# A change to a kernel

A Trainium2 kernel in Tile for eight cores. Each change is traced through the code before it is run; then its result is given, and at the end why.

## The inputs

From the reference program:

~~~python
kernel_name = 'mk_adaln_d1_jaxref_r8_361d2b'
~~~

The reference program's inputs, by name, type and shape, before any split over the cores:

~~~text
L0_attn_x: bfloat16 [2, 1024, 256]
L0_attn_wq: bfloat16 [256, 2048]
L0_attn_bq: bfloat16 [2048]
L0_attn_wkv: bfloat16 [256, 1024]
L0_attn_bkv: bfloat16 [1024]
L0_attn_wo: bfloat16 [2048, 256]
L0_ffn_gate_w: bfloat16 [8, 256]
L0_ffn_expert_w: bfloat16 [8, 256, 256]
L0_ffn_expert_b: bfloat16 [8, 256]
L0_c: bfloat16 [2, 256]
L0_wmod: bfloat16 [256, 1536]
~~~

## The kernel

This version passes the check below.

~~~python
import ml_dtypes
import numpy as np
import concourse.bass as bass
from concourse import mybir
BF = mybir.dt.bfloat16
F32 = mybir.dt.float32
ALU = mybir.AluOpType
ACT = mybir.ActivationFunctionType
T = 1024
E = 256
D = 128
NH = 4
SCALE = float(1.0 / np.sqrt(128.0))
EPS = 1e-5
RL_MIN = 1e-30
RL_MAX = 1e30
def input_shard_spec():
    grp = ("core_b", "hbm")
    return {
        "L0_attn_x": ("core_a", None, None),
        "L0_attn_wq": (None, grp),
        "L0_attn_bq": (grp,),
        "L0_attn_wkv": (None, grp),
        "L0_attn_bkv": (grp,),
        "L0_attn_wo": (grp, None),
        "L0_ffn_expert_w": (("core_a", "core_b", "hbm"), None, None),
    }
def _bf(a):
    return np.ascontiguousarray(a, dtype=np.float32).astype(ml_dtypes.bfloat16)
def _pe_t():
    pos = np.arange(T, dtype=np.float32)[:, None]
    i = np.arange(0, D, 2, dtype=np.float32)
    inv_freq = np.exp(-(np.log(np.float32(10000.0)) * i / np.float32(D))).astype(np.float32)
    ang = pos * inv_freq
    pe = np.zeros((T, D), dtype=np.float32)
    pe[:, 0::2] = np.sin(ang)
    pe[:, 1::2] = np.cos(ang)
    return _bf(pe.T)
def _sel():
    s = np.zeros((5, 128, 128), dtype=np.float32)
    for q in range(128):
        s[4, q, (q % 8) * 16 + q // 8] = 1.0
    for t in range(4):
        for k in range(128):
            b, i = k // 64, k % 16
            s[t, k, b * 64 + t * 16 + i] = 1.0
    return _bf(s.transpose(1, 0, 2))
def kernel(tc, ins, outs):
    nc = tc.nc
    x = ins["L0_attn_x"]
    wq, bq = ins["L0_attn_wq"], ins["L0_attn_bq"]
    wkv, bkv = ins["L0_attn_wkv"], ins["L0_attn_bkv"]
    wo = ins["L0_attn_wo"]
    gate_w, ew, eb = ins["L0_ffn_gate_w"], ins["L0_ffn_expert_w"], ins["L0_ffn_expert_b"]
    c, wmod = ins["L0_c"], ins["L0_wmod"]
    out = outs[0]
    pe_d = nc.inline_tensor(_pe_t(), name="pe_t")
    sel_d = nc.inline_tensor(_sel(), name="sel_t")
    with (
        tc.sbuf_pool(name="const", bufs=1) as cp,
        tc.sbuf_pool(name="work", bufs=2) as wp,
        tc.sbuf_pool(name="pp", bufs=14) as pp,
        tc.psum_pool(name="psS", bufs=3) as psS,
        tc.psum_pool(name="psO", bufs=1) as psO,
        tc.psum_pool(name="psM", bufs=2) as psM,
    ):
        V, S, P, G = nc.vector, nc.scalar, nc.tensor, nc.gpsimd
        x_sb = cp.tile([128, 8, E], BF, name="x_sb")
        x_res = cp.tile([128, 8, E], BF, name="x_res")
        c3 = cp.tile([3, E], BF, name="c3")
        wmod_sb = cp.tile([128, 2, 6 * E], BF, name="wmod_sb")
        wkv_sb = cp.tile([128, 2, 256], BF, name="wkv_sb")
        wq_sb = cp.tile([128, 2, 512], BF, name="wq_sb")
        peT = cp.tile([128, T], BF, name="peT")
        b6 = cp.tile([6, D], BF, name="b6")
        ew_sb = cp.tile([128, 2, E], BF, name="ew_sb")
        wo_sb = cp.tile([128, NH, E], BF, name="wo_sb")
        gw_sb = cp.tile([8, E], BF, name="gw_sb")
        eb_sb = cp.tile([8, E], BF, name="eb_sb")
        sel = cp.tile([128, 5, 128], BF, name="sel")
        ident = cp.tile([128, 128], BF, name="ident")
        ones_bf = cp.tile([128, 128], BF, name="ones_bf")
        eps_t = cp.tile([128, 1], F32, name="eps_t")
        warm = cp.tile([128, 512], BF, name="warm")
        s6 = cp.tile([128, 2, 8], BF, name="s6")
        sg = cp.tile([128, 2, 4], F32, name="sg")
        modT = cp.tile([128, 16, 4], F32, name="modT")
        ca1 = cp.tile([128, 2], F32, name="ca1")
        gT = cp.tile([128, 2, 2, 4], F32, name="gT")
        gc1 = cp.tile([128, 2, 2, 4], F32, name="gc1")
        gc2 = cp.tile([128, 2, 2, 4], F32, name="gc2")
        hT = [cp.tile([128, T], BF, name=f"hT{k}") for k in range(2)]
        mv = cp.tile([128, 8, 2], F32, name="mv")
        rstd = cp.tile([128, 8], F32, name="rstd")
        xn = cp.tile([128, 8, E], BF, name="xn")
        bT = cp.tile([128, 8], F32, name="bT")
        KT = cp.tile([128, T], BF, name="KT")
        QT = cp.tile([128, NH, T], BF, name="QT")
        rla = cp.tile([128, 8, NH], F32, name="rla")
        Va = cp.tile([128, 8, 130], BF, name="Va")
        wo_ga = cp.tile([128, NH, E], BF, name="wo_ga")
        gaR = cp.tile([128, E], BF, name="gaR")
        gwT = cp.tile([128, 2, 8], BF, name="gwT")
        gbR = cp.tile([128, E], F32, name="gbR")
        cbR = cp.tile([128, E], F32, name="cbR")
        sbR = cp.tile([128, E], F32, name="sbR")
        WeT = cp.tile([128, 8, 2, E], BF, name="WeT")
        ewT = cp.tile([128, 2, E], BF, name="ewT")
        PIECES = ((0, 4), (4, 3), (7, 1))
        pay = [cp.tile([128, n * E + 2 * (q == 7)], BF, name=f"pay{q}") for q, n in PIECES]
        rcv = [cp.tile([128, n * E + 2 * (q == 7)], BF, name=f"rcv{q}") for q, n in PIECES]
        fin = [cp.tile([128, 8, E], BF, name=f"fin{p}") for p in range(2)]
        mine = [cp.tile([128, E], BF, name=f"mine{p}") for p in range(2)]
        rcv_s = [cp.tile([128, 4 * E], BF, name=f"rcv_s{p}") for p in range(2)]
        fin_s = [cp.tile([128, 8, E], BF, name=f"fin_s{p}") for p in range(2)]
        mine_s = [cp.tile([128, E], BF, name=f"mine_s{p}") for p in range(2)]
        xb = x[0, :, :].rearrange("(n p) e -> p n e", p=128)
        wmod_r = wmod[:, :].rearrange("(k p) n -> p k n", p=128)
        with tc.collective(
            replica_groups=[list(range(8))],
            shared_outs=[WeT[:]] + [t[:] for t in rcv + fin + rcv_s + fin_s],
            sems=11,
        ) as cc, tc.manual_schedule():
            def all_gather(dst, src, sem):
                inc = cc.remote_dma_broadcast_einops(dst, src, remote_sem=sem, repeat="R p f -> S p R f")
                cc.wait_inc(sem, inc, acquire=[dst])
            def all_to_all(dst, src, sem):
                inc = cc.remote_dma_broadcast_einops(dst, src, remote_sem=sem, rearrange="R (S i) f -> S (R i) f")
                cc.wait_inc(sem, inc, acquire=[dst])
            S.preload_act_table_set("natural_log_exp_and_others")
            pid = nc.scalar.partition_id()
            nc.sync.dma_start(out=x_sb[:, 0:2, :], in_=xb[:, 0:2, :])
            nc.sync.dma_start(out=c3[1:3, :], in_=c[:, :])
            nc.sync.dma_start(out=x_sb[:, 2:4, :], in_=xb[:, 2:4, :])
            nc.scalar.dma_start(out=c3[0:1, :], in_=c[bass.ds(pid // 4, 1), :])
            nc.sync.dma_start(out=wmod_sb[:, :, 0:512], in_=wmod_r[:, :, 0:512])
            nc.sync.dma_start(out=wkv_sb[:], in_=wkv[:, :].rearrange("(k p) n -> p k n", p=128))
            nc.sync.dma_start(out=wq_sb[:], in_=wq[:, :].rearrange("(k p) n -> p k n", p=128))
            nc.sync.dma_start(out=peT[:, 0:512], in_=pe_d[:, 0:512])
            nc.sync.dma_start(out=x_sb[:, 4:8, :], in_=xb[:, 4:8, :])
            nc.sync.dma_start(out=wmod_sb[:, :, 512:768], in_=wmod_r[:, :, 512:768])
            nc.sync.dma_start(out=wo_sb[:], in_=wo[:, :].rearrange("(h p) n -> p h n", p=128))
            nc.sync.dma_start(out=peT[:, 512:1024], in_=pe_d[:, 512:1024])
            nc.sync.dma_start(out=sel[:], in_=sel_d[:])
            nc.sync.dma_start(out=ew_sb[:], in_=ew[0, :, :].rearrange("(k p) d -> p k d", p=128))
            nc.sync.dma_start(out=wmod_sb[:, :, 768:1536], in_=wmod_r[:, :, 768:1536])
            for n in range(8):
                nc.sync.dma_start(
                    out=x_res[:, n, :], in_=x[0, n * 128 : (n + 1) * 128, :].rearrange("(i s) e -> s i e", s=8)
                )
            G.memset(ones_bf[:], 1.0)
            G.memset(eps_t[:], EPS)
            G.affine_select(
                out=ident[:], in_=ones_bf[:], pattern=[[1, 128]], compare_op=ALU.is_equal, fill=0.0, base=0,
                channel_multiplier=-1,
            )
            nc.gpsimd.dma_start(out=b6[0:4, :], in_=bq[:].rearrange("(h p) -> h p", p=128))
            nc.gpsimd.dma_start(out=b6[4:6, :], in_=bkv[:].rearrange("(o p) -> o p", o=2))
            G.memset(Va[:, :, 128:130], 1.0)
            nc.gpsimd.dma_start(out=gw_sb[:], in_=gate_w[:, :])
            nc.gpsimd.dma_start(out=eb_sb[:], in_=eb[:, :])
            def warm_up(n, pool=psM, tag="m"):
                pw = pool.tile([128, 512], F32, tag=tag, name="ps_warm")
                for _ in range(n):
                    P.matmul(pw[:], lhsT=warm[:, 0:128], rhs=warm[:], start=True, stop=True)
            def mod_matmuls(lo, hi, pool=psM, tag="m"):
                psm = pool.tile([128, 512], F32, tag=tag, name="ps_mod")
                for ch in range(lo, hi):
                    for k in range(2):
                        P.matmul(
                            psm[:, (ch - lo) * 8 : (ch - lo) * 8 + 6],
                            lhsT=wmod_sb[:, k, ch * 128 : (ch + 1) * 128],
                            rhs=s6[:, k, 0:6],
                            start=(k == 0),
                            stop=(k == 1),
                        )
                v = psm[:, 0 : (hi - lo) * 8].rearrange("p (n c) -> p n c", c=8)
                hi_t = cp.tile([128, 8, 4], F32, name=f"modhi{lo}")
                V.tensor_copy(hi_t[:, 0 : hi - lo, 0:3], v[:, :, 0:3])
                return v, hi_t
            def mod_finish(lo, hi, v, hi_t):
                V.tensor_tensor(modT[:, lo:hi, 0:3], hi_t[:, 0 : hi - lo, 0:3], v[:, :, 3:6], ALU.add)
            reps = {}
            def rep_of(name, src, own=False):
                reps[name] = []
                for k in range(2):
                    t = cp.tile([128, 128], BF, name=f"rep_{name}{k}")
                    if own:
                        G.tensor_copy(t[:], src[:, k, 0:1].broadcast_to([128, 128]))
                    else:
                        G.tensor_copy(
                            t[:].rearrange("p (b m) -> p b m", b=2),
                            src[:, k, 1:3].unsqueeze(2).broadcast_to([128, 2, 64]),
                        )
                    reps[name].append(t)
            def row_of(name):
                psr = psM.tile([128, 512], F32, tag="m", name="ps_row")
                for k in range(2):
                    P.matmul(
                        psr[:, k * 128 : (k + 1) * 128], lhsT=reps[name][k][:], rhs=ident[:], start=True, stop=True
                    )
                return psr[:, 0:E]
            def stats(ns):
                sts = []
                for n in ns:
                    st = wp.tile([128, 6], F32, tag="st", bufs=4, name="st")
                    V.bn_stats(st[:], x_sb[:, n, :])
                    sts.append(st)
                for n, st in zip(ns, sts):
                    V.bn_aggr(mv[:, n, :], st[:])
            def rstd_of(dst, var):
                t1 = wp.tile([128, 8], F32, tag="lnv", name="lnv")
                n = dst.shape[1]
                S.activation(t1[:, 0:n], var, ACT.Ln, bias=eps_t[:])
                S.activation(dst, t1[:, 0:n], ACT.Exp, scale=-0.5)
            def normalise(n):
                V.tensor_scalar(
                    xn[:, n, :], x_sb[:, n, :], mv[:, n, 0:1], rstd[:, n : n + 1], ALU.subtract, ALU.mult
                )
            pst = {}
            def ln_transposes(n):
                hh = n // 4
                if n % 4 == 0:
                    for k in range(2):
                        pst[k] = psM.tile([128, 512], BF, tag="m", name=f"ps_t{k}")
                for k in range(2):
                    P.transpose(
                        pst[k][:, (n % 4) * 128 : (n % 4) * 128 + 128], xn[:, n, k * 128 : (k + 1) * 128], ident[:]
                    )
            def hT_evac(hh):
                cs = slice(hh * 512, (hh + 1) * 512)
                V.tensor_scalar(hT[0][:, cs], pst[0][:], ca1[:, 0:1], modT[:, 0, 0:1], ALU.mult, ALU.add)
                S.activation(hT[1][:, cs], pst[1][:], ACT.Identity, bias=modT[:, 1, 0:1], scale=ca1[:, 1:2])
            def evac_bias_pe(dst, ps, bias, cs, add):
                if add:
                    qb = wp.tile([128, 512], BF, tag="qb", bufs=3, name="qb")
                    S.activation(qb[:], ps[:], ACT.Identity, bias=bias)
                    eng = V if add == "dve" else G
                    return lambda: eng.tensor_tensor(dst, qb[:], peT[:, cs], ALU.add)
                V.scalar_tensor_tensor(dst, ps[:], bias, peT[:, cs], ALU.add, ALU.add)
                return lambda: None
            def k_proj(hh, add=None):
                cs = slice(hh * 512, (hh + 1) * 512)
                psk = psM.tile([128, 512], F32, tag="m", name="ps_k")
                for k in range(2):
                    P.matmul(psk[:], lhsT=wkv_sb[:, k, 0:128], rhs=hT[k][:, cs], start=(k == 0), stop=(k == 1))
                return evac_bias_pe(KT[:, cs], psk, bT[:, 4:5], cs, add)
            def q_proj(hh, h, add=None, pool=psS, tag="S"):
                cs = slice(hh * 512, (hh + 1) * 512)
                psq = pool.tile([128, 512], F32, tag=tag, name="ps_q")
                for k in range(2):
                    P.matmul(
                        psq[:], lhsT=wq_sb[:, k, h * 128 : (h + 1) * 128], rhs=hT[k][:, cs],
                        start=(k == 0), stop=(k == 1),
                    )
                return evac_bias_pe(QT[:, h, cs], psq, bT[:, h : h + 1], cs, add)
            def v_proj(hh):
                psv = psM.tile([128, 4, 128], F32, tag="m", name="ps_v")
                for n in range(4):
                    for k in range(2):
                        P.matmul(
                            psv[:, n, :],
                            lhsT=hT[k][:, hh * 512 + n * 128 : hh * 512 + (n + 1) * 128],
                            rhs=wkv_sb[:, k, 128:256],
                            start=(k == 0),
                            stop=(k == 1),
                        )
                S.copy(Va[:, hh * 4 : hh * 4 + 4, 0:128], psv[:])
            pts = {}
            acc_o = {}
            def s_unit(qt, kb):
                pss = psS.tile([128, 512], F32, tag="S", name="ps_s")
                P.matmul(
                    pss[:], lhsT=KT[:, kb * 128 : (kb + 1) * 128], rhs=QT[:, :, qt * 128 : (qt + 1) * 128],
                    start=True, stop=True,
                )
                pt = pp.tile([128, 512], BF, tag="P", name="pt")
                S.activation(pt[:], pss[:], ACT.Exp, scale=SCALE)
                if kb == qt:
                    dv = pt[:].rearrange("p (h q) -> p h q", h=NH)
                    G.affine_select(
                        out=dv, in_=dv, pattern=[[0, NH], [1, 128]], compare_op=ALU.is_ge, fill=0.0, base=0,
                        channel_multiplier=-1,
                    )
                pts[(qt, kb)] = pt
            def pv_unit(qt, kb, first, last):
                if first:
                    acc_o[0] = psO.tile([128, 512], F32, tag="oA", name="ps_oA")
                    acc_o[1] = psO.tile([128, 512], F32, tag="oB", name="ps_oB")
                pt = pts.pop((qt, kb))
                for h in range(NH):
                    P.matmul(
                        acc_o[h // 2][:, (h % 2) * 129 : (h % 2) * 129 + 129],
                        lhsT=pt[:, h * 128 : (h + 1) * 128],
                        rhs=Va[:, kb, 0:129],
                        start=(first and h % 2 == 0),
                        stop=last,
                        skip_group_check=True,
                    )
            at_of, aT_of = {}, {}
            def o_evac(qt, split=False):
                at, rls, ovs = [], [], []
                for i in range(2):
                    ov = acc_o[i][:, 0:258].rearrange("p (h c) -> p h c", h=2)
                    rl = rla[:, qt, 2 * i : 2 * i + 2]
                    V.reciprocal(rl, ov[:, :, 128])
                    rls.append(rl)
                    ovs.append(ov)
                for i in range(2):
                    t = wp.tile([128, 2, 128], BF, tag=f"at{i}", name="at")
                    if split and i == 1:
                        for h in range(2):
                            S.mul(t[:, h, :], ovs[i][:, h, 0:128], rls[i][:, h : h + 1])
                    else:
                        V.tensor_tensor(
                            t[:], ovs[i][:, :, 0:128], rls[i].unsqueeze(2).broadcast_to([128, 2, 128]), ALU.mult
                        )
                    at.append(t)
                at_of[qt] = at
            def o_transposes(qt, split=False):
                at = at_of.pop(qt)
                aT = [wp.tile([128, 2, 128], BF, tag=f"aT{i}", bufs=4, name="aT") for i in range(2)]
                if split:
                    for i in range(2):
                        psa = psM.tile([128, 2, 128], BF, tag="m", name="ps_at")
                        for h in range(2):
                            P.transpose(psa[:, h, :], at[i][:, h, :], sel[:, 4, :])
                        if i == 0:
                            V.tensor_scalar(aT[i][:], psa[:], bT[:, 5:6], None, ALU.add)
                        else:
                            S.activation(aT[i][:], psa[:], ACT.Identity, bias=bT[:, 5:6])
                else:
                    psa = psM.tile([128, NH, 128], BF, tag="m", name="ps_at")
                    for h in range(NH):
                        P.transpose(psa[:, h, :], at[h // 2][:, h % 2, :], sel[:, 4, :])
                    for i in range(2):
                        V.tensor_scalar(aT[i][:], psa[:, 2 * i : 2 * i + 2, :], bT[:, 5:6], None, ALU.add)
                aT_of[qt] = aT
            def out_proj(qt):
                aT = aT_of.pop(qt)
                piece = 0 if qt < 4 else 1 if qt < 7 else 2
                q0 = PIECES[piece][0]
                psp = psM.tile([128, 512], F32, tag="m", name="ps_p")
                for h in range(NH):
                    P.matmul(
                        psp[:, 0:E], lhsT=aT[h // 2][:, h % 2, :], rhs=wo_ga[:, h, :],
                        start=(h == 0), stop=(h == NH - 1),
                    )
                V.scalar_tensor_tensor(
                    pay[piece][:, (qt - q0) * E : (qt - q0 + 1) * E], x_res[:, qt, :], 0.25, psp[:, 0:E],
                    ALU.mult, ALU.add,
                )
            WOVEN, TAIL, SLOW = range(3)
            def moe(p, mode, src, mine, fin, sems):
                tail = mode == TAIL
                ps1 = psM.tile([128, 512], F32, tag="m", name="ps_x1")
                for t in range(4):
                    if tail and t == 3:
                        warm_up(1, psS, "S")
                    P.matmul(ps1[:, 0:E], lhsT=sel[:, t, :], rhs=src[t], start=(t == 0), stop=(t == 3))
                yield
                if tail:
                    warm_up(7, psS, "S")
                st = wp.tile([128, 6], F32, tag="st", bufs=4, name="st2")
                V.bn_stats(st[:], ps1[:, 0:E])
                mv2 = wp.tile([128, 2], F32, tag="mv2", name="mv2")
                V.bn_aggr(mv2[:], st[:])
                yield
                rs2 = wp.tile([128, 1], F32, tag="rs2", name="rs2")
                rstd_of(rs2[:], mv2[:, 1:2])
                xc = wp.tile([128, E], F32, tag="xc", name="xc")
                V.scalar_tensor_tensor(xc[:], ps1[:, 0:E], mv2[:, 0:1], cbR[:], ALU.subtract, ALU.mult)
                yield
                x1 = wp.tile([128, E], F32, tag="x1", name="x1")
                S.copy(x1[:], ps1[:, 0:E])
                h2 = wp.tile([128, E], BF, tag="h2", name="h2")
                V.scalar_tensor_tensor(h2[:], xc[:], rs2[:], sbR[:], ALU.mult, ALU.add)
                yield
                h2T = []
                for k in range(2):
                    pst2 = psM.tile([128, 128], BF, tag="m", name="ps_h2")
                    P.transpose(pst2[:], h2[:, k * 128 : (k + 1) * 128], ident[:])
                    t = wp.tile([128, 128], BF, tag=f"h2T{k}", name=f"h2T{k}")
                    if k == 0:
                        V.tensor_copy(t[:], pst2[:])
                    else:
                        S.copy(t[:], pst2[:])
                    h2T.append(t)
                yield
                psg = psM.tile([128, 512], F32, tag="m", name="ps_g")
                for k in range(2):
                    P.matmul(psg[:, 0:8], lhsT=h2T[k][:], rhs=gwT[:, k, :], start=(k == 0), stop=(k == 1))
                def y_mm(j):
                    if mode == WOVEN and j % 2 == 0:
                        psy = psO.tile([128, 512], F32, tag="acc", name="ps_y")
                    elif mode == WOVEN:
                        psy = psM.tile([128, 512], F32, tag="m", name="ps_y")
                    elif tail and j == 3:
                        psy = psO.tile([128, 512], F32, tag="oA", name="ps_y")
                    else:
                        psy = psS.tile([128, 512], F32, tag="S", name="ps_y")
                    for k in range(2):
                        P.matmul(
                            psy[:], lhsT=h2T[k][:], rhs=WeT[:, 2 * j : 2 * j + 2, k, :],
                            start=(k == 0), stop=(k == 1),
                        )
                    return psy
                psy = {}
                if tail:
                    for j in range(4):
                        psy[j] = y_mm(j)
                else:
                    psy[0] = y_mm(0)
                yield
                lg = wp.tile([128, 8], F32, tag="lg", name="lg")
                V.tensor_copy(lg[:], psg[:, 0:8])
                mx = wp.tile([128, 8], F32, tag="mx", name="mx")
                V.max(mx[:], lg[:])
                nm = wp.tile([128, 1], F32, tag="nm", name="nm")
                V.tensor_scalar(nm[:], mx[:, 0:1], -1.0, None, ALU.mult)
                ee = wp.tile([128, 8], F32, tag="ee", name="ee")
                S.activation(ee[:], lg[:], ACT.Exp, bias=nm[:])
                yield
                ww = wp.tile([128, 8], F32, tag="ww", name="ww")
                sm = wp.tile([128, 1], F32, tag="sm", name="sm")
                V.scalar_tensor_tensor(ww[:], lg[:], mx[:, 1:2], ee[:], ALU.is_ge, ALU.mult, accum_out=sm[:])
                wb = wp.tile([128, 8], BF, tag="wb", name="wb")
                G.tensor_copy(wb[:], ww[:])
                psw = psM.tile([128, 128], BF, tag="m", name="ps_w")
                wT = wp.tile([8, 128], BF, tag="wT", name="wT")
                t1 = wp.tile([128, E], F32, tag="t1", name="t1")
                if tail:
                    ys = [wp.tile([128, 2, E], BF, tag=f"ys{j}", name=f"ys{j}") for j in range(4)]
                    psb = psO.tile([128, 512], F32, tag="acc", name="ps_acc")
                    P.transpose(psw[0:8, :], wb[:], ident[:])
                    for j in range(4):
                        for i in range(2):
                            e = 2 * j + i
                            y = psy[j][:, i * E : (i + 1) * E]
                            if j % 2 == 0:
                                V.tensor_scalar(ys[j][:, i, :], y, ww[:, e : e + 1], None, ALU.mult)
                            else:
                                S.mul(ys[j][:, i, :], y, ww[:, e : e + 1])
                    V.tensor_copy(wT[:], psw[0:8, :])
                    V.reciprocal(sm[:], sm[:])
                    order = [(0, 0), (1, 0), (0, 1), (1, 1), (2, 0), (3, 0), (2, 1), (3, 1)]
                    for n, (j, i) in enumerate(order):
                        if n == 7:
                            P.matmul(psb[:, 0:E], lhsT=wT[:], rhs=eb_sb[:], start=False, stop=False)
                        P.matmul(psb[:, 0:E], lhsT=ident[:], rhs=ys[j][:, i, :], start=(n == 0), stop=(n == 7))
                    V.tensor_tensor(t1[:], psb[:, 0:E], gbR[:], ALU.mult)
                else:
                    acc = wp.tile([128, E], F32, tag="acc", name="acc")
                    def y_add(j):
                        for i in range(2):
                            e = 2 * j + i
                            y = psy[j][:, i * E : (i + 1) * E]
                            if e == 0:
                                V.tensor_scalar(acc[:], y, ww[:, 0:1], None, ALU.mult)
                            else:
                                V.scalar_tensor_tensor(acc[:], y, ww[:, e : e + 1], acc[:], ALU.mult, ALU.add)
                    y_add(0)
                    yield
                    P.transpose(psw[0:8, :], wb[:], ident[:])
                    V.tensor_copy(wT[:], psw[0:8, :])
                    psy[1] = y_mm(1)
                    y_add(1)
                    yield
                    psy[2] = y_mm(2)
                    y_add(2)
                    yield
                    psy[3] = y_mm(3)
                    yield
                    y_add(3)
                    V.reciprocal(sm[:], sm[:])
                    yield
                    psb = psM.tile([128, 512], F32, tag="m", name="ps_acc")
                    P.matmul(psb[:, 0:E], lhsT=wT[:], rhs=eb_sb[:], start=True, stop=True)
                    V.scalar_tensor_tensor(acc[:], psb[:, 0:E], 1.0, acc[:], ALU.mult, ALU.add)
                    yield
                    V.tensor_tensor(t1[:], acc[:], gbR[:], ALU.mult)
                V.scalar_tensor_tensor(mine[p][:], t1[:], sm[:], x1[:], ALU.mult, ALU.add)
                if tail:
                    for bb in range(2):
                        rows = slice(bb * 64, bb * 64 + 64)
                        all_gather(fin[p][rows, :, :], mine[p][rows, :], sems[bb])
                    for bb in range(2):
                        store(p, fin, nc.sync, bb, bb + 1)
                else:
                    all_gather(fin[p][:], mine[p][:], sems[0])
            def store(p, fin, eng, b0=0, b1=2):
                ov = out[b0:b1, p * 512 : (p + 1) * 512, :].rearrange("b (m r) e -> b m (r e)", r=8)
                eng.dma_start(out=ov, in_=fin[p][b0 * 64 : b1 * 64, :, :].rearrange("p r e -> p (r e)"))
            def slow_path():
                pay_s = cp.tile([128, 8 * E], BF, name="pay_s")
                maskw = cp.tile([128, 2 * T], F32, name="maskw")
                G.memset(maskw[:], 3.0e38)
                G.affine_select(
                    out=maskw[:], in_=maskw[:], pattern=[[-1, 2 * T]], compare_op=ALU.is_ge, fill=-3.0e38,
                    base=T - 128, channel_multiplier=1,
                )
                with tc.For_i(0, 8, 1) as qt:
                    aTs = [wp.tile([128, 128], BF, tag=f"aTs{h}", name="aTs") for h in range(NH)]
                    for h in range(NH):
                        sm_t = wp.tile([128, T], F32, tag="sm_t", name="sm_t")
                        for i in range(2):
                            pss = psS.tile([128, 512], F32, tag="S", name="ps_ss")
                            P.matmul(
                                pss[:], lhsT=QT[:, h, bass.ds(qt * 128, 128)], rhs=KT[:, i * 512 : (i + 1) * 512],
                                start=True, stop=True,
                            )
                            V.scalar_tensor_tensor(
                                sm_t[:, i * 512 : (i + 1) * 512], pss[:], SCALE,
                                maskw[:, bass.ds((7 - qt) * 128 + i * 512, 512)], ALU.mult, ALU.min,
                            )
                        nmx = wp.tile([128, 1], F32, tag="nmx", name="nmx")
                        V.tensor_reduce(nmx[:], sm_t[:], mybir.AxisListType.X, ALU.max, negate=True)
                        pb = wp.tile([128, T], BF, tag="pb", name="pb")
                        ls = wp.tile([128, 1], F32, tag="ls", name="ls")
                        S.activation(pb[:], sm_t[:], ACT.Exp, bias=nmx[:], accum_out=ls[:])
                        psp_t = psM.tile([128, 8, 128], BF, tag="m", name="ps_pt")
                        for kb in range(8):
                            P.transpose(psp_t[:, kb, :], pb[:, kb * 128 : (kb + 1) * 128], ident[:])
                        pT = wp.tile([128, 8, 128], BF, tag="pT", name="pT")
                        V.tensor_copy(pT[:], psp_t[:])
                        pso_s = psM.tile([128, 512], F32, tag="m", name="ps_os")
                        for kb in range(8):
                            P.matmul(
                                pso_s[:, 0:128], lhsT=pT[:, kb, :], rhs=Va[:, kb, 0:128], start=(kb == 0), stop=(kb == 7)
                            )
                        V.reciprocal(ls[:], ls[:])
                        at_s = wp.tile([128, 128], BF, tag="at_s", name="at_s")
                        V.tensor_scalar(at_s[:], pso_s[:, 0:128], ls[:], None, ALU.mult)
                        psa_s = psM.tile([128, 128], BF, tag="m", name="ps_as")
                        P.transpose(psa_s[:], at_s[:], sel[:, 4, :])
                        V.tensor_scalar(aTs[h][:], psa_s[:], bT[:, 5:6], None, ALU.add)
                    psp = psM.tile([128, 512], F32, tag="m", name="ps_ps")
                    for h in range(NH):
                        P.matmul(psp[:, 0:E], lhsT=aTs[h][:], rhs=wo_ga[:, h, :], start=(h == 0), stop=(h == NH - 1))
                    V.scalar_tensor_tensor(
                        pay_s[:, bass.ds(qt * E, E)], x_res[:, bass.ds(qt, 1), :].rearrange("p o e -> p (o e)"), 0.25,
                        psp[:, 0:E], ALU.mult, ALU.add,
                    )
                for p in range(2):
                    all_to_all(rcv_s[p][:], pay_s[:, p * 4 * E : (p + 1) * 4 * E], cc.sems[7 + p])
                for p in range(2):
                    src = [rcv_s[p][:, t * E : (t + 1) * E] for t in range(4)]
                    for _ in moe(p, SLOW, src, mine_s, fin_s, cc.sems[9 + p : 10 + p]):
                        pass
                    store(p, fin_s, nc.sync)
            V.memset(warm[:], 0.0)
            warm_up(6)
            psc = psM.tile([128, 512], BF, tag="m", name="ps_c")
            for k in range(2):
                P.transpose(psc[:, k * 4 : k * 4 + 3], c3[:, k * 128 : (k + 1) * 128], ident[0:3, 0:3])
            cv = psc[:, 0:8].rearrange("p (k c) -> p k c", k=2)[:, :, 0:3]
            warm_up(2, psS, "S")
            stats((0, 1))
            lnv0 = wp.tile([128, 8], F32, tag="lnv", name="lnv")
            S.activation(lnv0[:, 0:2], mv[:, 0:2, 1], ACT.Ln, bias=eps_t[:])
            S.activation(sg[:, :, 0:3], cv, ACT.Exp, scale=-1.0)
            S.activation(rstd[:, 0:2], lnv0[:, 0:2], ACT.Exp, scale=-0.5)
            sts = []
            for n in (2, 3):
                st = wp.tile([128, 6], F32, tag="st", bufs=4, name="st")
                V.bn_stats(st[:], x_sb[:, n, :])
                sts.append(st)
            V.tensor_scalar(sg[:, :, 0:3], sg[:, :, 0:3], 1.0, None, ALU.add)
            V.bn_aggr(mv[:, 2, :], sts[0][:])
            V.bn_aggr(mv[:, 3, :], sts[1][:])
            rstd_of(rstd[:, 2:4], mv[:, 2:4, 1])
            V.reciprocal(sg[:, :, 0:3], sg[:, :, 0:3])
            normalise(0)
            V.tensor_tensor(s6[:, :, 0:3], sg[:, :, 0:3], cv, ALU.mult)
            V.tensor_tensor(sg[:, :, 0:3], sg[:, :, 0:3], cv, ALU.mult)
            normalise(1)
            V.tensor_tensor(s6[:, :, 3:6], sg[:, :, 0:3], s6[:, :, 0:3], ALU.subtract)
            normalise(2)
            normalise(3)
            for n in range(2):
                ln_transposes(n)
            psm = psO.tile([128, 512], F32, tag="acc", name="ps_mod0")
            for ch in range(4):
                for k in range(2):
                    for j in range(2):
                        P.matmul(
                            psm[:, ch * 4 : ch * 4 + 3], lhsT=wmod_sb[:, k, ch * 128 : (ch + 1) * 128],
                            rhs=s6[:, k, j * 3 : j * 3 + 3], start=(k == 0 and j == 0), stop=(k == 1 and j == 1),
                        )
            pmv = psm[:, 0:16].rearrange("p (n c) -> p n c", c=4)
            V.tensor_scalar(ca1[:], pmv[:, 2:4, 0], 1.0, None, ALU.add)
            V.tensor_copy(modT[:, 0:2, 0:3], pmv[:, 0:2, 0:3])
            for n in range(2, 4):
                ln_transposes(n)
            hT_evac(0)
            psc2 = psO.tile([128, 512], BF, tag="oA", name="ps_c2")
            P.transpose(psc2[:, 0:6], b6[:, :], ident[0:6, 0:6])
            V.tensor_copy(bT[:, 0:6], psc2[:, 0:6])
            stats((4, 5))
            q_proj(0, 0)
            fk = k_proj(0, "dve")
            f1 = q_proj(0, 1, "pool")
            fk()
            f1()
            q_proj(0, 2)
            f3 = q_proj(0, 3, "dve", psO, "oB")
            f3()
            v_proj(0)
            stats((6, 7))
            def second_half():
                gsrc = modT[:, 4:16, :].rearrange("p (a b) c -> p a b c", a=2)[:, :, 0:2, 0:3]
                v, hi_t = mod_matmuls(4, 12, psO, "acc")
                yield
                rstd_of(rstd[:, 4:8], mv[:, 4:8, 1])
                mod_finish(4, 12, v, hi_t)
                yield
                normalise(4)
                normalise(5)
                V.tensor_scalar(gc1[:, :, :, 0:3], gsrc, 0.0, 2.0, ALU.is_ge, ALU.mult)
                yield
                ln_transposes(4)
                ln_transposes(5)
                normalise(6)
                normalise(7)
                V.tensor_scalar(gc1[:, :, :, 0:3], gc1[:, :, :, 0:3], -1.0, None, ALU.add)
                yield
                ln_transposes(6)
                ln_transposes(7)
                hT_evac(1)
                V.tensor_tensor(gc2[:, :, :, 0:3], gc1[:, :, :, 0:3], gsrc, ALU.mult)
                yield
                k_proj(1)
                V.scalar_tensor_tensor(
                    gT[:, :, :, 0:3], gc2[:, :, :, 0:3], 0.25, gc1[:, :, :, 0:3], ALU.max, ALU.mult
                )
                rep_of("ga", gT[:, 0], own=True)
                yield
                f = q_proj(1, 1, "pool")
                f()
                yield
                S.copy(gaR[:], row_of("ga"))
                f = q_proj(1, 3, "pool")
                f()
                rep_of("sb", modT[:, 6:8, :])
                yield
                q_proj(1, 0)
                yield
                q_proj(1, 2)
                v_proj(1)
                V.tensor_tensor(wo_ga[:], wo_sb[:], gaR[:].unsqueeze(1).broadcast_to([128, NH, E]), ALU.mult)
                rep_of("cb", modT[:, 8:10, :])
                rep_of("gb", gT[:, 1])
                yield
            def middle():
                psw = psM.tile([128, 2, E], BF, tag="m", name="ps_we")
                for ko in range(2):
                    for kd in range(2):
                        P.transpose(
                            psw[:, kd, ko * 128 : (ko + 1) * 128], ew_sb[:, ko, kd * 128 : (kd + 1) * 128], ident[:]
                        )
                S.copy(ewT[:], psw[:])
                all_gather(
                    WeT[:].rearrange("p r k f -> p r (k f)"), ewT[:].rearrange("p k f -> p (k f)"), cc.sems[0]
                )
                yield
                S.copy(sbR[:], row_of("sb"))
                yield
                S.activation(cbR[:], row_of("cb"), ACT.Identity, bias=1.0)
                yield
                S.copy(gbR[:], row_of("gb"))
                yield
                psg = psM.tile([128, 1024], BF, tag="m", name="ps_gw")
                for k in range(2):
                    P.transpose(psg[:, k * 8 : k * 8 + 8], gw_sb[:, k * 128 : (k + 1) * 128], ident[0:8, 0:8])
                V.tensor_copy(gwT[:], psg[:, 0:16].rearrange("p (k e) -> p k e", k=2))
                yield
            s_list = [(qt, kb) for qt in range(8) for kb in [qt] + list(range(qt))]
            p_list = [(qt, kb) for qt in range(8) for kb in list(range(qt)) + [qt]]
            LAG = 3
            NS = len(s_list)
            O_STEP = {0: 11, 1: 12, 2: 13, 3: 14}
            MOE0_AT = (18, 19, 20, 21, 22, 24, 25, 27, 29, 31, 33, 35, 36)
            seq, n = [], 0
            for m in range(len(p_list) + LAG):
                n = m - LAG
                if m < NS:
                    seq.append(("S", m))
                if n >= 0:
                    seq.append(("P", n))
            i = 0
            while i < len(seq) - 2:
                kind, idx = seq[i]
                if kind == "P" and idx > 0 and p_list[idx][0] != p_list[idx - 1][0] and seq[i + 1][0] == "S":
                    seq[i], seq[i + 1] = seq[i + 1], seq[i]
                    i += 1
                i += 1
            events = {}
            half = second_half()
            fillers = [half]
            moe0 = moe(0, WOVEN, [rcv[0][:, t * E : (t + 1) * E] for t in range(4)], mine, fin, cc.sems[4:5])
            step = -1
            for kind, idx in seq:
                if kind == "S":
                    step += 1
                    if s_list[idx] == (4, 4):
                        for _ in half:
                            pass
                        fillers = [middle()]
                    s_unit(*s_list[idx])
                    if step < LAG:
                        for f in fillers:
                            next(f, None)
                    continue
                qt, kb = p_list[idx]
                n = idx + LAG
                pv_unit(qt, kb, idx == 0 or p_list[idx - 1][0] != qt, kb == qt)
                if kb == qt and qt < 7:
                    o_evac(qt, split=True)
                    events.setdefault(n + 2, []).append(("T", qt))
                    events.setdefault(max(n + 4, O_STEP.get(qt, 0)), []).append(("O", qt))
                for what, q in events.pop(n, []):
                    if what == "T":
                        o_transposes(q)
                    else:
                        out_proj(q)
                        if q == 3:
                            all_to_all(rcv[0][:], pay[0][:], cc.sems[1])
                        if q == 6:
                            all_to_all(rcv[1][:], pay[1][:], cc.sems[2])
                for f in fillers:
                    next(f, None)
                if n in MOE0_AT:
                    next(moe0)
            assert not events
            o_evac(7, split=True)
            for f in fillers:
                for _ in f:
                    pass
            okc = cp.tile([128, 8 * NH], F32, name="okc")
            okb = cp.tile([128, 1], BF, name="okb")
            rlf = rla[:].rearrange("p q h -> p (q h)")
            V.tensor_scalar(okc[:], rlf, RL_MAX, None, ALU.is_le)
            V.scalar_tensor_tensor(okc[:], rlf, RL_MIN, okc[:], ALU.is_ge, ALU.mult, accum_out=okb[:])
            warm_up(2, psS, "S")
            o_transposes(7, split=True)
            pso = psO.tile([128, 512], F32, tag="oA", name="ps_ok")
            P.matmul(pso[:, 0:1], lhsT=ones_bf[:], rhs=okb[:], start=True, stop=True)
            V.tensor_scalar(
                pay[2][:, E : E + 2], pso[:, 0:1].broadcast_to([128, 2]), float(128 * 8 * NH), None, ALU.is_equal
            )
            warm_up(1, psS, "S")
            out_proj(7)
            all_to_all(rcv[2][:], pay[2][:], cc.sems[3])
            for _ in moe0:
                pass
            store(0, fin, nc.sync)
            warm_up(3, psS, "S")
            bad_t = cp.tile([1, 1], mybir.dt.int32, name="bad")
            src = [rcv[1][:, t * E : (t + 1) * E] for t in range(3)] + [rcv[2][:, 0:E]]
            for step, _ in enumerate(moe(1, TAIL, src, mine, fin, cc.sems[5:7])):
                if step == 5:
                    psf = psO.tile([128, 512], F32, tag="oB", name="ps_flag")
                    P.matmul(psf[0:1, 0:1], lhsT=rcv[2][:, E : E + 1], rhs=ones_bf[:, 0:1], start=True, stop=True)
            V.tensor_scalar(bad_t[:], psf[0:1, 0:1], 128.0, None, ALU.not_equal)
            bad = nc.values_load(bad_t[0:1, 0:1], min_val=0, max_val=1)
            with tc.If(bad > 0):
                slow_path()
~~~

## The check

Each version is built for the chip and then run in the instruction-level simulator with its race detector on. The run must end, and the outputs must be finite and agree with the reference within bounds. A version can fail by a data race, a semaphore race, a deadlock, NaN or inf, wrong values, a read of memory that it has not written, or a refusal by the build. The simulator fills memory that was never written with NaN and refuses most reads of bytes that still belong to an earlier tile. Tile gives a tile its slot at its first write; tiles of one tag take their slots in the order in which the code first writes them, while other ready work may be reordered; a deadlock over slots is found when the kernel is built.

## Change 1, to the kernel above

~~~diff
--- before.py
+++ after.py
@@ -218,54 +218,47 @@
                     xn[:, n, :], x_sb[:, n, :], mv[:, n, 0:1], rstd[:, n : n + 1], ALU.subtract, ALU.mult
                 )
             pst = {}
-            def ln_transposes(n):
-                hh = n // 4
-                if n % 4 == 0:
+            def ln_transposes(n, w, pool=psM, tags=("m", "m")):
+                if n % w == 0:
                     for k in range(2):
-                        pst[k] = psM.tile([128, 512], BF, tag="m", name=f"ps_t{k}")
+                        pst[k] = pool.tile([128, w * 128], BF, tag=tags[k], name=f"ps_t{k}")
+                c = (n % w) * 128
                 for k in range(2):
-                    P.transpose(
-                        pst[k][:, (n % 4) * 128 : (n % 4) * 128 + 128], xn[:, n, k * 128 : (k + 1) * 128], ident[:]
-                    )
-            def hT_evac(hh):
-                cs = slice(hh * 512, (hh + 1) * 512)
+                    P.transpose(pst[k][:, c : c + 128], xn[:, n, k * 128 : (k + 1) * 128], ident[:])
+            def hT_evac(cs, both=False):
                 V.tensor_scalar(hT[0][:, cs], pst[0][:], ca1[:, 0:1], modT[:, 0, 0:1], ALU.mult, ALU.add)
-                S.activation(hT[1][:, cs], pst[1][:], ACT.Identity, bias=modT[:, 1, 0:1], scale=ca1[:, 1:2])
-            def evac_bias_pe(dst, ps, bias, cs, add):
-                if add:
-                    qb = wp.tile([128, 512], BF, tag="qb", bufs=3, name="qb")
-                    S.activation(qb[:], ps[:], ACT.Identity, bias=bias)
-                    eng = V if add == "dve" else G
-                    return lambda: eng.tensor_tensor(dst, qb[:], peT[:, cs], ALU.add)
-                V.scalar_tensor_tensor(dst, ps[:], bias, peT[:, cs], ALU.add, ALU.add)
-                return lambda: None
-            def k_proj(hh, add=None):
-                cs = slice(hh * 512, (hh + 1) * 512)
-                psk = psM.tile([128, 512], F32, tag="m", name="ps_k")
-                for k in range(2):
-                    P.matmul(psk[:], lhsT=wkv_sb[:, k, 0:128], rhs=hT[k][:, cs], start=(k == 0), stop=(k == 1))
-                return evac_bias_pe(KT[:, cs], psk, bT[:, 4:5], cs, add)
-            def q_proj(hh, h, add=None, pool=psS, tag="S"):
-                cs = slice(hh * 512, (hh + 1) * 512)
-                psq = pool.tile([128, 512], F32, tag=tag, name="ps_q")
+                if both:
+                    V.tensor_scalar(hT[1][:, cs], pst[1][:], ca1[:, 1:2], modT[:, 1, 0:1], ALU.mult, ALU.add)
+                else:
+                    S.activation(hT[1][:, cs], pst[1][:], ACT.Identity, bias=modT[:, 1, 0:1], scale=ca1[:, 1:2])
+            def proj(cs, w, dst, bias, eng, pool, tag):
+                n = cs.stop - cs.start
+                ps = pool.tile([128, 512], F32, tag=tag, name="ps_qk")
                 for k in range(2):
                     P.matmul(
-                        psq[:], lhsT=wq_sb[:, k, h * 128 : (h + 1) * 128], rhs=hT[k][:, cs],
-                        start=(k == 0), stop=(k == 1),
+                        ps[:, 0:n], lhsT=w[:, k, :], rhs=hT[k][:, cs], start=(k == 0), stop=(k == 1 and eng == "dve")
                     )
-                return evac_bias_pe(QT[:, h, cs], psq, bT[:, h : h + 1], cs, add)
-            def v_proj(hh):
-                psv = psM.tile([128, 4, 128], F32, tag="m", name="ps_v")
-                for n in range(4):
+                if eng == "dve":
+                    V.scalar_tensor_tensor(dst, ps[:, 0:n], bias, peT[:, cs], ALU.add, ALU.add)
+                else:
+                    P.matmul(ps[:, 0:n], lhsT=ident[:], rhs=peT[:, cs], start=False, stop=True)
+                    S.activation(dst, ps[:, 0:n], ACT.Identity, bias=bias)
+            def k_proj(cs, eng, pool=psM, tag="m"):
+                proj(cs, wkv_sb[:, :, 0:128], KT[:, cs], bT[:, 4:5], eng, pool, tag)
+            def q_proj(cs, h, eng, pool=psS, tag="S"):
+                proj(cs, wq_sb[:, :, h * 128 : (h + 1) * 128], QT[:, h, cs], bT[:, h : h + 1], eng, pool, tag)
+            def v_proj(n0, n1, eng, pool=psM, tag="m"):
+                psv = pool.tile([128, n1 - n0, 128], F32, tag=tag, name="ps_v")
+                for n in range(n0, n1):
                     for k in range(2):
                         P.matmul(
-                            psv[:, n, :],
-                            lhsT=hT[k][:, hh * 512 + n * 128 : hh * 512 + (n + 1) * 128],
-                            rhs=wkv_sb[:, k, 128:256],
-                            start=(k == 0),
-                            stop=(k == 1),
+                            psv[:, n - n0, :], lhsT=hT[k][:, n * 128 : (n + 1) * 128], rhs=wkv_sb[:, k, 128:256],
+                            start=(k == 0), stop=(k == 1),
                         )
-                S.copy(Va[:, hh * 4 : hh * 4 + 4, 0:128], psv[:])
+                if eng == "dve":
+                    V.tensor_copy(Va[:, n0:n1, 0:128], psv[:])
+                else:
+                    S.copy(Va[:, n0:n1, 0:128], psv[:])
             pts = {}
             acc_o = {}
             def s_unit(qt, kb):
@@ -570,15 +563,11 @@
             V.bn_aggr(mv[:, 3, :], sts[1][:])
             rstd_of(rstd[:, 2:4], mv[:, 2:4, 1])
             V.reciprocal(sg[:, :, 0:3], sg[:, :, 0:3])
-            normalise(0)
             V.tensor_tensor(s6[:, :, 0:3], sg[:, :, 0:3], cv, ALU.mult)
             V.tensor_tensor(sg[:, :, 0:3], sg[:, :, 0:3], cv, ALU.mult)
+            V.tensor_tensor(s6[:, :, 3:6], sg[:, :, 0:3], s6[:, :, 0:3], ALU.subtract)
+            normalise(0)
             normalise(1)
-            V.tensor_tensor(s6[:, :, 3:6], sg[:, :, 0:3], s6[:, :, 0:3], ALU.subtract)
-            normalise(2)
-            normalise(3)
-            for n in range(2):
-                ln_transposes(n)
             psm = psO.tile([128, 512], F32, tag="acc", name="ps_mod0")
             for ch in range(4):
                 for k in range(2):
@@ -590,63 +579,71 @@
             pmv = psm[:, 0:16].rearrange("p (n c) -> p n c", c=4)
             V.tensor_scalar(ca1[:], pmv[:, 2:4, 0], 1.0, None, ALU.add)
             V.tensor_copy(modT[:, 0:2, 0:3], pmv[:, 0:2, 0:3])
-            for n in range(2, 4):
-                ln_transposes(n)
-            hT_evac(0)
-            psc2 = psO.tile([128, 512], BF, tag="oA", name="ps_c2")
+            ln_transposes(0, 2)
+            ln_transposes(1, 2)
+            qa, qb = slice(0, 256), slice(256, 512)
+            hT_evac(qa)
+            psc2 = psO.tile([128, 512], BF, tag="acc", name="ps_c2")
             P.transpose(psc2[:, 0:6], b6[:, :], ident[0:6, 0:6])
             V.tensor_copy(bT[:, 0:6], psc2[:, 0:6])
-            stats((4, 5))
-            q_proj(0, 0)
-            fk = k_proj(0, "dve")
-            f1 = q_proj(0, 1, "pool")
-            fk()
-            f1()
-            q_proj(0, 2)
-            f3 = q_proj(0, 3, "dve", psO, "oB")
-            f3()
-            v_proj(0)
-            stats((6, 7))
+            normalise(2)
+            normalise(3)
+            q_proj(qa, 0, "dve")
+            k_proj(qa, "act")
+            q_proj(qa, 1, "act")
+            q_proj(qa, 2, "dve")
+            ln_transposes(2, 2, psO, ("oA", "oB"))
+            ln_transposes(3, 2, psO, ("oA", "oB"))
+            q_proj(qa, 3, "act", psM, "m")
+            hT_evac(qb, both=True)
+            hh = slice(512, 1024)
             def second_half():
                 gsrc = modT[:, 4:16, :].rearrange("p (a b) c -> p a b c", a=2)[:, :, 0:2, 0:3]
+                q_proj(qb, 0, "dve", psO, "acc")
+                k_proj(qb, "act")
+                v_proj(0, 2, "dve")
+                yield
+                q_proj(qb, 1, "act")
+                q_proj(qb, 2, "dve")
+                q_proj(qb, 3, "act", psM, "m")
+                stats((4, 5))
+                yield
+                v_proj(2, 4, "act")
+                stats((6, 7))
+                rstd_of(rstd[:, 4:8], mv[:, 4:8, 1])
                 v, hi_t = mod_matmuls(4, 12, psO, "acc")
                 yield
-                rstd_of(rstd[:, 4:8], mv[:, 4:8, 1])
                 mod_finish(4, 12, v, hi_t)
-                yield
                 normalise(4)
                 normalise(5)
-                V.tensor_scalar(gc1[:, :, :, 0:3], gsrc, 0.0, 2.0, ALU.is_ge, ALU.mult)
-                yield
-                ln_transposes(4)
-                ln_transposes(5)
+                yield
                 normalise(6)
                 normalise(7)
+                V.tensor_scalar(gc1[:, :, :, 0:3], gsrc, 0.0, 2.0, ALU.is_ge, ALU.mult)
+                ln_transposes(4, 4)
+                ln_transposes(5, 4)
+                yield
+                ln_transposes(6, 4)
+                ln_transposes(7, 4)
+                hT_evac(hh)
                 V.tensor_scalar(gc1[:, :, :, 0:3], gc1[:, :, :, 0:3], -1.0, None, ALU.add)
                 yield
-                ln_transposes(6)
-                ln_transposes(7)
-                hT_evac(1)
+                k_proj(hh, "dve")
                 V.tensor_tensor(gc2[:, :, :, 0:3], gc1[:, :, :, 0:3], gsrc, ALU.mult)
-                yield
-                k_proj(1)
                 V.scalar_tensor_tensor(
                     gT[:, :, :, 0:3], gc2[:, :, :, 0:3], 0.25, gc1[:, :, :, 0:3], ALU.max, ALU.mult
                 )
                 rep_of("ga", gT[:, 0], own=True)
                 yield
-                f = q_proj(1, 1, "pool")
-                f()
-                yield
+                q_proj(hh, 1, "act")
+                q_proj(hh, 0, "dve")
+                rep_of("sb", modT[:, 6:8, :])
+                yield
+                q_proj(hh, 3, "act")
+                q_proj(hh, 2, "dve")
                 S.copy(gaR[:], row_of("ga"))
-                f = q_proj(1, 3, "pool")
-                f()
-                rep_of("sb", modT[:, 6:8, :])
-                yield
-                q_proj(1, 0)
-                yield
-                q_proj(1, 2)
-                v_proj(1)
+                yield
+                v_proj(4, 8, "act")
                 V.tensor_tensor(wo_ga[:], wo_sb[:], gaR[:].unsqueeze(1).broadcast_to([128, NH, E]), ALU.mult)
                 rep_of("cb", modT[:, 8:10, :])
                 rep_of("gb", gT[:, 1])
~~~

### Trace

1. The hunks in order.
   - `ln_transposes(n, w, pool, tags)`: tile width `w*128`, and pool and tags become arguments. `hT_evac(cs, both)` takes a slice.
   - `proj` replaces `evac_bias_pe`. Its "act" arm adds `peT` through an identity matmul, and the "qb" work tile is gone. `k_proj` and `q_proj` take slices, `v_proj` takes block numbers, and all three take engine names.
   - Prologue: the `s6` low part moves before `normalise(0)`, and `normalise(2)`/`(3)` move later.
   - First half: two 256-column quarters `qa` and `qb`. `psc2` moves to tag "acc", and the second pair of transposes uses "oA"/"oB".
   - `second_half`: the `qb` projections, `v_proj(0,2)`, `v_proj(2,4)` and the stats of 4..7 enter the generator. Later work is regrouped around the yields.

2. Operands of `proj`. `w[:, k, :]` is [128,128] bf16, `hT[k][:, cs]` is 256 or 512 columns, and the output is at most 512 fp32, one bank. In the "act" arm the group is start at k=0, no stop at k=1, then `P.matmul(ps[:, 0:n], lhsT=ident[:], rhs=peT[:, cs], start=False, stop=True)`. This accumulates onto the same columns with no other group in that bank. The Trainium skill's PSUM page says a matmul without `first_mm` adds where the bit is set, so the sum is Q+pe, and ScalarE then adds the bias. `peT` columns come from the two DMAs of 512. Legal.

3. Is `hT_evac` consistent in shape? For `qa` the tiles are [128,256] and `hT[0][:, cs]` is 256 wide; `hh` uses w=4, giving 512 on both sides. `pst` is overwritten by `ln_transposes(2, 2, psO, ...)`, but `hT_evac(qa)` is written earlier, so it read the first pair. The `both=True` branch uses `ca1[:, 1:2]` and `modT[:, 1, 0:1]`, both already written. This closes.

4. Prologue reads. `normalise(2)` and `normalise(3)` need `rstd[:, 2:4]`, set by `rstd_of(rstd[:, 2:4], ...)` above, and they precede `ln_transposes(2, ...)`. `s6[:, :, 3:6]` is written before the `ps_mod0` matmuls. `bT` is written before the first `q_proj`. Every read has its writer.

5. Does attention read K, Q or V too early? S0=(0,0), S1=(1,1) and S2=(1,0) touch blocks 0 and 1 only, inside `qa`. S3=(2,2) needs `qb`, supplied by chunks 1 and 2 of `second_half`, which run after S0 and S1. P0 reads `Va[:, 0]`, filled by `v_proj(0, 2, "dve")` in chunk 1. P3=(2,0) onward uses blocks already filled. S10=(4,4) drains the generator first. Order holds.

6. Banks: "S" 3, "acc", "oA", "oB" 1 each, "m" 2, total 8. On "acc" the sequence through `second_half` is ps_mod0, ps_c2, `q_proj(qb, 0)`, `ps_mod`, each with its readers written before the next tile. On "oA"/"oB" the `pst` pair is evacuated by `hT_evac(qb, both=True)` before `pv_unit(0,0)` opens the accumulators. Both sequences close.

7. Tag "m" through the generator, chunk by chunk:
   - chunk 1, `k_proj(qb, "act")` and `v_proj(0, 2, "dve")`
   - chunk 2, `q_proj(qb, 3, "act", psM, "m")`
   - chunk 3, `v_proj(2, 4, "act")`
   - chunk 4, `mod_finish` and `normalise(4)`, `(5)`, no "m"
   - chunk 5, `ln_transposes(4, 4)` and `ln_transposes(5, 4)`: n=4 allocates two "m" tiles, first written here
   - chunk 6, `ln_transposes(6, 4)`, `(7, 4)`, then `hT_evac(hh)`

   Between chunks 5 and 6 both "m" slots are held, and only `hT_evac(hh)` frees them. What else is issued in that gap?

8. Fillers run after S0, S1 and S2 (`if step < LAG`): chunks 1, 2, 3. Afterwards there is one per P: P0 chunk 4, P1 chunk 5, P2 chunk 6. The swap pass exchanges P1 with S5, which changes neither the P order nor the count, since S beyond step 2 returns by `continue`.

9. The events. P0=(0,0) has kb==qt and n=0+3=3: `o_evac(0)` and `events.setdefault(n + 2, []).append(("T", qt))`, so T(0) is due at n=5. P2 is (1,1) with n=5. In the loop body `events.pop(n, [])` comes before `for f in fillers: next(f, None)`. So at P2 the code writes `o_transposes(0)` first and chunk 6 second.

10. `o_transposes(0)` has `split=False` and allocates `psa = psM.tile([128, NH, 128], BF, tag="m", name="ps_at")`, whose first write is `P.transpose(psa[:, h, :], ...)`. Both "m" slots belong to `ps_t0` and `ps_t1`. Those are released by the V and S reads of `hT_evac(hh)`, which need the transposes of n=6 and 7. The latter are TensorE instructions written after the psa transposes.

11. Could another order rescue it? The transposes of 6 and 7 write tiles that already own slots, so a free scheduler might lift them ahead. The body runs under `tc.manual_schedule()`, whose name indicates that written order is kept; its implementation is not printed. The PSUM page states that MATMULs start and complete in program order on TensorE, and transposes are matmuls, so in written order psa blocks the queue ahead of the instructions that would free its slot. The cycle is psa transpose → slot of `ps_t` → `hT_evac(hh)` → transposes 6/7 → behind psa.

12. Cross-check with the earlier version: there the third chunk normalised 4 and 5, the fourth (at P0, n=3) held `ln_transposes(4)` and `(5)`, and the fifth (at P1, n=4) held 6, 7 and `hT_evac(1)`. Both slots were free again before T(0) at n=5. The regrouping moved the pair one chunk later, so the event now falls inside the gap. The count thus agrees with the passing code.

13. Remaining places. `k_proj(hh, "dve")`, `rep_of` and `row_of("ga")` keep writer before reader, because `rep_of("ga")` is in chunk 7 and `row_of("ga")` in chunk 9. `wo_ga` is built in chunk 10 at P6, before `out_proj(0)` at n=11. No semaphore or collective line changed.

14. Ranking: no value, shape or uninitialised-read fault stands. The slot cycle on tag "m" at P2 is met when the schedule is built and does not depend on data. The only doubt is whether the scheduler may reorder TensorE work past the blocked transpose. The forecast is a deadlock over slots.

Verdict before the run: it deadlocks (chance of passing: 10 in 100).

### Result

The version deadlocked.

~~~text
concourse.bass_interp.DeadlockException: Deadlock detected!
Tile ps_at_452 (needed by I-453, InstMatmult from kernel.py::328) is waiting for a slot of tag 'm' of pool 'psM' (bufs=2); all of that tag's slots are held by ps_t0_433, ps_t1_434.
If the tiles on a line above must be live at the same time, raise bufs= for their tag or give some of them another tag.
Core 0, ins I-454, InstMatmult from kernel.py::328 deadlocked waiting for instruction I-453, InstMatmult from kernel.py::328 to start in instruction I-454
Core 0, ins I-455, InstMatmult from kernel.py::328 deadlocked waiting for instruction I-453, InstMatmult from kernel.py::328 to start in instruction I-455
Core 0, ins I-457, InstTensorScalarPtr from kernel.py::330 deadlocked waiting for instruction I-455, InstMatmult from kernel.py::328 to complete in instruction I-457
Core 0, ins I-457, InstTensorScalarPtr from kernel.py::330 deadlocked waiting for instruction I-456, InstMatmult from kernel.py::328 to complete in instruction I-457
Core 0, ins I-457, InstTensorScalarPtr from kernel.py::330 deadlocked waiting for instruction I-454, InstMatmult from /opt
~~~

## Trying a fix

Steps 7 to 11 found this: ps_at_452, first written by I-453 at line 328, is the psa of o_transposes(0); holders ps_t0_433 and ps_t1_434 are the chunk 5 pair. The repair must keep the pair's first write and hT_evac(hh) in one chunk.

~~~diff
--- before.py
+++ after.py
@@ -621,7 +621,7 @@
                 normalise(7)
                 V.tensor_scalar(gc1[:, :, :, 0:3], gsrc, 0.0, 2.0, ALU.is_ge, ALU.mult)
+                yield
                 ln_transposes(4, 4)
                 ln_transposes(5, 4)
-                yield
                 ln_transposes(6, 4)
                 ln_transposes(7, 4)
~~~

At P2 psa is now written first and its two VectorE reads follow at once; then ps_t0 and ps_t1 are filled and evacuated in chunk 6 with no other "m" tile between. The yield count stays ten, so k_proj(hh) and wo_ga keep their places before S10 and out_proj(0). Bank and slot totals do not change. A fault hidden behind the build's stop remains possible, but the recount of the later tiles shows none. Chance of passing: 91 in 100.

The patched version passed the check.

The run confirms that closing the pair inside chunk 6 cures the slot cycle and that no second fault fails the check; it was not run on a chip. The cause says "must keep"; that is too strong, since the kernel before change 1 spread the pair over P0 and P1 and passed. Booking `o_transposes(0)` one P later would likely do too. Given up is writing the transposes of blocks 4 and 5 as early as P1.

## Why change 1 failed

That a tile gets its slot at its first write comes from the check's text; the message adds that this write waits while other tiles hold every slot of the tag. A tile that is opened before a `yield` and read only after it therefore keeps its slot from every event emitted between that opens a tile of the same tag. It deadlocks only where no slot is left and the instructions that would free one stand behind the blocked write. The kernel before the change also split these transposes, but opened and evacuated them before n=5.

On a chip. The build stops while the instructions are being ordered, so no program exists and nothing reaches a chip.

The trace in hindsight. The forecast of the trace was right, and by the real cause. Steps 7 to 10 decided it, and recounted they agree with the code. Step 12's comparison also holds.

One detail of step 13 is false: "`wo_ga` is built in chunk 10 at P6". The swap pass also puts S10=(4,4) ahead of P6=(3,0), so the drain `for _ in half` writes chunk 10 before S10. That is still ahead of `out_proj(0)` at n=11, so the forecast did not turn on it. The patched version keeps ten yields, and so the same order there.

Step 11 read the effect of `tc.manual_schedule()` from its name, since its implementation is not printed; the first result shows that the later transposes were not lifted past the blocked one.

To carry over. When work is regrouped between yields of a generator interleaved with other emitters, list for each yield which tiles of a shared tag are still unread, and check what the loop emits in that gap, including events booked earlier that run before the next chunk.
